# A change to a kernel

A Trainium2 kernel in Tile for eight cores. Each change is traced through the code before it is run; then its result is given, and at the end why.

## The inputs

From the reference program:

~~~python
kernel_name = 'mk_seq_preln_d1_jaxref_r8_a8c573'
_drawn_inputs = setup_float32
def setup_float32(seed: int=0):
    np.random.seed(seed)
    _w = jnp.asarray
    def _L0_attn_setup():
        import jax, jax.numpy as jnp
        import numpy as np
        B, T, E, H = (2, 256, 128, 16)
        D = E // H
        key = jax.random.key(0)
        k = jax.random.split(key, 6)
        return {'x': jax.random.normal(k[0], (B, T, E), dtype=jnp.float32), 'w_att_val': jax.random.normal(k[1], (H, D, D), dtype=jnp.float32) * (6.0 / D) ** 0.5, 'wv_w': jax.random.normal(k[2], (E, E), dtype=jnp.float32) * E ** (-0.5), 'wv_b': jnp.zeros((E,), dtype=jnp.float32), 'out_w': jax.random.normal(k[3], (E, E), dtype=jnp.float32) * E ** (-0.5), 'out_b': jnp.zeros((E,), dtype=jnp.float32)}
    _L0_attn_in = _L0_attn_setup()
    def _L0_ffn_setup():
        import jax, jax.numpy as jnp
        import numpy as np
        B, T, C, E, K, CAP, H = (8, 256, 128, 8, 2, 512, 512)
        key = jax.random.key(0)
        ks = jax.random.split(key, 6)
        s = 0.02
        return {'x': jax.random.normal(ks[0], (B, T, C), jnp.float32), 'rw1': s * jax.random.normal(ks[1], (C, H), jnp.float32), 'rb1': jnp.zeros((H,), jnp.float32), 'rw2': s * jax.random.normal(ks[2], (H, E), jnp.float32), 'rb2': jnp.zeros((E,), jnp.float32), 'ew1': s * jax.random.normal(ks[3], (E, C, H), jnp.float32), 'eb1': jnp.zeros((E, H), jnp.float32), 'ew2': s * jax.random.normal(ks[4], (E, H, C), jnp.float32), 'eb2': jnp.zeros((E, C), jnp.float32)}
    _L0_ffn_in = _L0_ffn_setup()
    _d = {'L0_attn_x': _L0_attn_in['x'], 'L0_attn_w_att_val': _L0_attn_in['w_att_val'], 'L0_attn_wv_w': _L0_attn_in['wv_w'], 'L0_attn_wv_b': _L0_attn_in['wv_b'], 'L0_attn_out_w': _L0_attn_in['out_w'], 'L0_attn_out_b': _L0_attn_in['out_b'], 'L0_ffn_rw1': _L0_ffn_in['rw1'], 'L0_ffn_rb1': _L0_ffn_in['rb1'], 'L0_ffn_rw2': _L0_ffn_in['rw2'], 'L0_ffn_rb2': _L0_ffn_in['rb2'], 'L0_ffn_ew1': _L0_ffn_in['ew1'], 'L0_ffn_eb1': _L0_ffn_in['eb1'], 'L0_ffn_ew2': _L0_ffn_in['ew2'], 'L0_ffn_eb2': _L0_ffn_in['eb2']}
    _x0 = _d['L0_attn_x']
    _d['L0_attn_x'] = jax.random.normal(jax.random.fold_in(jax.random.key(0), 1), (8, 512, 128), dtype=_x0.dtype)
    del _x0
    return _d
def setup_float32(seed=0):
    import zlib
    import numpy as np
    out = dict(_drawn_inputs(seed))
    spreads = {'L0_attn_wv_b': (0.0, 0.1),
     'L0_attn_out_b': (0.0, 0.1),
     'L0_ffn_rb1': (0.0, 0.1),
     'L0_ffn_rb2': (0.0, 0.1),
     'L0_ffn_eb1': (0.0, 0.757),
     'L0_ffn_eb2': (0.0, 0.1)}
    factors = {'L0_ffn_ew1': 2.693}
    for name, (base, spread) in spreads.items():
        noise = np.random.default_rng([zlib.crc32(name.encode()), seed]).standard_normal(out[name].shape)
        drawn = base * np.exp(spread * noise) if base else spread * noise
        out[name] = jnp.asarray(drawn.astype(out[name].dtype))
    for name, factor in factors.items():
        out[name] = (out[name] * factor).astype(out[name].dtype)
    return out
def setup_inputs():
    return {k: jnp.asarray(v).astype(jnp.bfloat16) for k, v in setup_float32(0).items()}
~~~

## The kernel

This version passes the check below.

~~~python
import numpy as np
import ml_dtypes
import concourse.bass as bass
import concourse.tile as tile
from concourse import mybir
from concourse.replica_groups import get_dma_mask_from_physical
from concourse.libnrt import CoreAddress, logical_to_physical_core_id
BF = mybir.dt.bfloat16
F32 = mybir.dt.float32
AF = mybir.ActivationFunctionType
OP = mybir.AluOpType
PSUM = bass.MemoryType.PSUM
def input_shard_spec():
    return {"L0_attn_x": (("core_a", "core_b", "hbm"), None, None)}
def kernel(tc, ins, outs):
    nc = tc.nc
    out = outs[0]
    x_d = ins["L0_attn_x"]
    NCH, NH, D, E, NE, HID = 4, 16, 8, 128, 8, 512
    cmat = np.zeros((128, 256), np.float32)
    cmat[:, 0:128] = np.eye(128)
    cmat[:, 128:256] = np.triu(np.ones((128, 128)), 1)
    cmat_d = nc.inline_tensor(cmat.astype(ml_dtypes.bfloat16), name="cmat")
    rk = np.zeros((8, 8, 128), np.float32)
    for p in range(8):
        rk[p, :p, :] = 1.0
    rk_d = nc.inline_tensor(rk, name="rankmask")
    RZ_MIN, RZ_MAX = 1e-30, 1e25
    SCALE = 1.0 / float(np.sqrt(8.0))
    groups = [list(range(8))]
    with (
        tc.tile_pool(name="const", bufs=1) as cp,
        tc.tile_pool(name="pp", bufs=14) as pp,
        tc.tile_pool(name="hp", bufs=4) as hp,
        tc.tile_pool(name="wk", bufs=2) as wk,
        tc.tile_pool(name="sc", bufs=5, space=PSUM) as scp,
        tc.tile_pool(name="zp", bufs=1, space=PSUM) as zp,
        tc.tile_pool(name="mp", bufs=1, space=PSUM) as mp,
        tc.tile_pool(name="op", bufs=1, space=PSUM) as op_,
    ):
        xt = cp.tile([128, NCH, E], BF, name="xt")
        cm = cp.tile([128, 256], BF, name="cm")
        wbd = cp.tile([128, 4, 128], BF, name="wbd")
        wvn = cp.tile([128, 128], BF, name="wvn")
        won = cp.tile([128, 128], BF, name="won")
        wvb = cp.tile([128, 1], BF, name="wvb")
        outb = cp.tile([1, 128], BF, name="outb")
        rb2b = cp.tile([128, NE], BF, name="rb2b")
        wraw = cp.tile([128, 9, HID], BF, name="wraw")
        wlast = cp.tile([128, 9, HID], BF, name="wlast")
        w1 = cp.tile([128, 9, HID], BF, name="w1")
        w2 = cp.tile([128, NE, 4, E], BF, name="w2")
        rw2 = cp.tile([128, 4, NE], BF, name="rw2")
        b2b = cp.tile([128, NE, E], BF, name="b2b")
        rmask = cp.tile([8, 128], F32, name="rmask")
        ident, tri = cm[:, 0:128], cm[:, 128:256]
        rw1_d, ew1_d = ins["L0_ffn_rw1"], ins["L0_ffn_ew1"]
        xpad = cp.tile([128, NCH, NH, 32], BF, name="xpad")
        nc.gpsimd.memset(wbd[:].bitcast(mybir.dt.uint32), 0)
        nc.gpsimd.memset(xpad[:].bitcast(mybir.dt.uint32), 0)
        nc.gpsimd.memset(xpad[:, :, :, 8:9], 1.0)
        nc.sync.dma_start(out=xt[:], in_=x_d.rearrange("b (p c) e -> p (b c) e", c=NCH))
        nc.scalar.dma_start(out=cm[:], in_=cmat_d[:])
        nc.scalar.dma_start(out=wvn[:], in_=ins["L0_attn_wv_w"][:, :])
        watt = ins["L0_attn_w_att_val"].rearrange("(g j) d e -> j d g e", j=4)
        for j in range(4):
            nc.sync.dma_start(out=wbd[32 * j:32 * j + 8, :, 32 * j:32 * j + 8], in_=watt[j])
        nc.sync.dma_start(out=won[:], in_=ins["L0_attn_out_w"][:, :])
        nc.sync.dma_start(out=wvb[:], in_=ins["L0_attn_wv_b"].rearrange("(p o) -> p o", o=1))
        nc.sync.dma_start(out=outb[:], in_=ins["L0_attn_out_b"].rearrange("(o e) -> o e", o=1))
        nc.sync.dma_start(out=wraw[:, 0, :], in_=rw1_d[:, :])
        nc.sync.dma_start(out=wlast[:, 0, :], in_=rw1_d[127:128, :].broadcast_to([128, HID]))
        nc.sync.dma_start(out=wraw[:, 1:9, :], in_=ew1_d.rearrange("e c h -> c e h"))
        nc.sync.dma_start(
            out=wlast[:, 1:9, :],
            in_=ew1_d[:, 127:128, :].rearrange("e c h -> c e h").broadcast_to([128, NE, HID]),
        )
        nc.sync.dma_start(out=rw2[:], in_=ins["L0_ffn_rw2"].rearrange("(j p) e -> p j e", p=128))
        nc.sync.dma_start(
            out=rb2b[:], in_=ins["L0_ffn_rb2"].rearrange("(o e) -> o e", o=1).broadcast_to([128, NE]))
        nc.sync.dma_start(out=w2[:], in_=ins["L0_ffn_ew2"].rearrange("e (j p) c -> p e j c", p=128))
        nc.sync.dma_start(
            out=b2b[:],
            in_=ins["L0_ffn_eb2"].rearrange("(o e) c -> o e c", o=1).broadcast_to([128, NE, E]),
        )
        nc.sync.dma_start(out=w1[127:128, 0, :], in_=ins["L0_ffn_rb1"].rearrange("(o h) -> o h", o=1))
        nc.sync.dma_start(out=w1[127:128, 1:9, :], in_=ins["L0_ffn_eb1"].rearrange("(o e) h -> o e h", o=1))
        pid = nc.sync.partition_id()
        nc.sync.dma_start(out=rmask[:], in_=rk_d[bass.ds(pid, 1)].rearrange("o r m -> (o r) m"))
        cnt_sb = cp.tile([1, 8], F32, name="cnt_sb")
        cnt_all = cp.tile([8, 8], F32, name="cnt_all")
        mine = [cp.tile([128, E], BF, name=f"mine{c}") for c in range(NCH)]
        fin = [cp.tile([128, 8, E], BF, name=f"fin{c}") for c in range(NCH)]
        dgs = [cp.tile([128, NE, 128], BF, name=f"dg{c}") for c in range(NCH)]
        ones_row = cp.tile([1, 128], BF, name="ones_row")
        ones_col = cp.tile([128, 1], BF, name="ones_col")
        eps = cp.tile([128, 1], F32, name="eps")
        vaug = cp.tile([128, NCH, NH, 9], BF, name="vaug")
        x2 = [cp.tile([128, 128], BF, name=f"x2_{i}") for i in range(2)]
        wz = cp.tile([128, 512], BF, name="wz")
        nc.vector.memset(wz[:], 0.0)
        nc.vector.memset(eps[:], 1e-5)
        mhalf = cp.tile([128, 1], F32, name="mhalf")
        nc.vector.memset(mhalf[:], -0.5)
        nc.vector.memset(ones_row[:], 1.0)
        nc.vector.memset(ones_col[:], 1.0)
        nc.gpsimd.memset(vaug[:, :, :, 8:9], 1.0)
        for i in range(2):
            nc.gpsimd.memset(x2[i][:, 127:128], 1.0)
        nc.scalar.preload_act_table_set("natural_log_exp_and_others")
        with tc.collective(replica_groups=groups, sems=5, shared_outs=[cnt_all[:]] + [f[:] for f in fin]) as cc, tc.manual_schedule():
            s_cnt, *s_fin = cc.sems
            st = wk.tile([128, NCH, 6], F32, name="st")
            mv = wk.tile([128, NCH, 2], F32, name="mv")
            for c in range(NCH):
                nc.vector.bn_stats(out=st[:, c, :], in_=xt[:, c, :])
            for c in range(NCH):
                nc.vector.bn_aggr(out=mv[:, c, :], in_=st[:, c, :])
            lnv = wk.tile([128, NCH], F32, name="lnv")
            rstd = wk.tile([128, NCH], F32, name="rstd")
            nc.scalar.activation(lnv[:], mv[:, :, 1], AF.Ln, bias=eps[:])
            nc.scalar.activation(rstd[:], lnv[:], AF.Exp, scale=-0.5)
            xn = cp.tile([128, NCH, E], BF, name="xn")
            for c in range(NCH):
                nc.vector.tensor_scalar(
                    out=xpad[:, c, :, 0:8], in0=xt[:, c, :].rearrange("p (h d) -> p h d", d=8),
                    scalar1=mv[:, c, 0:1], scalar2=rstd[:, c:c + 1], op0=OP.subtract, op1=OP.mult,
                )
            def norm_x(c):
                nc.vector.tensor_scalar(
                    out=xn[:, c, :], in0=xt[:, c, :], scalar1=mv[:, c, 0:1], scalar2=rstd[:, c:c + 1],
                    op0=OP.subtract, op1=OP.mult,
                )
            xg = cp.tile([128, 4, 512], BF, name="xg")
            xw = cp.tile([128, 4, 512], BF, name="xw")
            wvT = cp.tile([128, 128], BF, name="wvT")
            woT = cp.tile([128, 128], BF, name="woT")
            xT = cp.tile([128, 512], BF, name="xT")
            xres = cp.tile([128, NCH, E], F32, name="xres")
            cb = cp.tile([128, 128], F32, name="cb")
            x1 = cp.tile([128, NCH, E], F32, name="x1")
            x2T = cp.tile([128, NCH, 128], BF, name="x2T")
            yall = cp.tile([128, NCH, NE, E], BF, name="yall")
            mask = cp.tile([128, NCH, NE], BF, name="mask")
            gate = cp.tile([128, NCH, NE], F32, name="gate")
            lsa = cp.tile([128, NCH, NE], F32, name="lsa")
            mxa = cp.tile([128, NCH, NE], F32, name="mxa")
            ob = op_.tile([128, 512], F32, name="o")
            o_r = ob[:, 0:144].rearrange("p (h d) -> p h d", d=9)
            hop_a = ob[:, 144:208].bitcast(BF)
            hop_b = ob[:, 256:384]
            hop_c = ob[:, 384:392]
            def warm(n):
                t = mp.tile([128, 512], F32, name="m")
                for _ in range(n):
                    nc.tensor.matmul(t[:], lhsT=wz[:, 0:128], rhs=wz[:], start=True, stop=True)
            def group_t(g, t):
                for c in range(NCH):
                    nc.tensor.transpose(t[:, 128 * c:128 * c + 128], xpad[:, c, 4 * g:4 * g + 4, :], ident)
                nc.vector.tensor_copy(out=xg[:, g, :], in_=t)
            def xw_chunk(c, g0, g1, pool, name, act):
                t = pool.tile([128, 4, 128], F32, name=name)
                for g in range(g0, g1):
                    nc.tensor.matmul(
                        t[:, g, :], lhsT=wbd[:, g, :], rhs=xg[:, g, 128 * c:128 * c + 128], start=True, stop=True)
                gs, cs = slice(g0, g1), slice(128 * c, 128 * c + 128)
                if act:
                    nc.scalar.activation(xw[:, gs, cs], t[:, gs, :], AF.Copy)
                else:
                    nc.vector.tensor_copy(out=xw[:, gs, cs], in_=t[:, gs, :])
            pss, pts = {}, {}
            def burst(p):
                c, g = divmod(p, 4)
                for j in range(4):
                    pss[4 * p + j] = scp.tile([128, 4, 128], F32, name="s")
                for js in ((0, 0), (1, 0), (2, 0), (0, 1), (1, 1), (2, 1), (0, 2), (1, 2), (2, 2), (3, 0),
                           (0, 3), (1, 3), (2, 3), (3, 1), (3, 2), (3, 3)):
                    j, s = js
                    nc.tensor.matmul(
                        pss[4 * p + j][:, s, :],
                        lhsT=xg[32 * j:32 * j + 32, g, 128 * s:128 * s + 128],
                        rhs=xw[32 * j:32 * j + 32, g, 128 * c:128 * c + 128],
                        start=True, stop=True,
                    )
            def expo(m):
                pt = pts[m] = pp.tile([128, 4, 128], BF, name="p")
                nc.scalar.activation(pt[:], pss.pop(m)[:], AF.Exp, scale=SCALE)
            def pv(m):
                h = m % 16
                pt = pts.pop(m)
                for s in range(4):
                    nc.tensor.matmul(
                        o_r[:, h, :], lhsT=pt[:, s, :], rhs=vaug[:, s, h, :], start=(s == 0), stop=(s == 3))
            okt = cp.tile([128, NCH, NH], BF, name="okt")
            flag = cp.tile([1, 1], mybir.dt.int32, name="flag")
            def post(c):
                rz = wk.tile([128, NH, 1], F32, name="rz")
                nc.vector.reciprocal(out=rz[:], in_=o_r[:, :, 8:9])
                big = wk.tile([128, NH], F32, name="big")
                nc.gpsimd.tensor_scalar(out=big[:], in0=rz[:, :, 0], scalar1=RZ_MIN, scalar2=None, op0=OP.is_ge)
                nc.gpsimd.tensor_scalar(out=okt[:, c, :], in0=rz[:, :, 0], scalar1=RZ_MAX, scalar2=None, op0=OP.is_le)
                nc.gpsimd.tensor_tensor(out=okt[:, c, :], in0=okt[:, c, :], in1=big[:], op=OP.mult)
                on = wk.tile([128, NH, 8], BF, name="on")
                nc.vector.tensor_tensor(out=on[:], in0=o_r[:, :, 0:8], in1=rz[:].broadcast_to([128, NH, 8]), op=OP.mult)
                yield
                nc.tensor.transpose(hop_a, on[:].rearrange("p h d -> p (h d)"), ident)
                oT = wk.tile([128, 128], BF, name="oT")
                nc.vector.tensor_copy(out=oT[:], in_=hop_a)
                yield
                nc.tensor.matmul(hop_b, lhsT=oT[:], rhs=woT[:], start=True, stop=True)
                nc.vector.tensor_tensor(out=x1[:, c, :], in0=hop_b, in1=xres[:, c, :], op=OP.add)
                st2 = wk.tile([128, 6], F32, name="st2")
                mv2 = wk.tile([128, 2], F32, name="mv2")
                nc.vector.bn_stats(out=st2[:], in_=x1[:, c, :])
                nc.vector.bn_aggr(out=mv2[:], in_=st2[:])
                nc.vector.tensor_scalar(out=mv2[:, 1:2], in0=mv2[:, 1:2], scalar1=1e-5, scalar2=None, op0=OP.add)
                yield
                r2 = wk.tile([128, 1], F32, name="r2")
                nc.gpsimd.tensor_tensor(out=r2[:], in0=mv2[:, 1:2], in1=mhalf[:], op=OP.pow)
                xx = x2[c % 2]
                nc.vector.tensor_scalar(
                    out=xx[:, 0:127], in0=x1[:, c, 0:127], scalar1=mv2[:, 0:1], scalar2=r2[:],
                    op0=OP.subtract, op1=OP.mult,
                )
                yield
                nc.tensor.transpose(hop_a, xx[:], ident)
                nc.vector.tensor_copy(out=x2T[:, c, :], in_=hop_a)
                yield
                hr = wk.tile([128, 4, 128], BF, name="hr")
                if c < 3:
                    z = zp.tile([128, 4, 128], F32, name="z")
                    for j in range(4):
                        nc.tensor.matmul(z[:, j, :], lhsT=w1[:, 0, 128 * j:128 * j + 128], rhs=x2T[:, c, :], start=True, stop=True)
                    nc.vector.tensor_scalar(out=hr[:], in0=z[:], scalar1=0.0, scalar2=None, op0=OP.max)
                else:
                    for q in range(2):
                        z = scp.tile([128, 2, 128], F32, name="s")
                        for j in range(2):
                            jj = 2 * q + j
                            nc.tensor.matmul(z[:, j, :], lhsT=w1[:, 0, 128 * jj:128 * jj + 128], rhs=x2T[:, c, :], start=True, stop=True)
                        if q == 0:
                            nc.vector.tensor_scalar(out=hr[:, 0:2, :], in0=z[:], scalar1=0.0, scalar2=None, op0=OP.max)
                        else:
                            nc.scalar.activation(hr[:, 2:4, :], z[:], AF.Relu)
                yield
                for j in range(4):
                    nc.tensor.matmul(hop_c, lhsT=hr[:, j, :], rhs=rw2[:, j, :], start=(j == 0), stop=(j == 3))
                ls = lsa[:, c, :]
                nc.vector.tensor_tensor(out=ls, in0=hop_c, in1=rb2b[:], op=OP.add)
                mx = mxa[:, c, :]
                nc.vector.max(out=mx, in_=ls)
                nc.vector.tensor_scalar(out=mask[:, c, :], in0=ls, scalar1=mx[:, 1:2], scalar2=None, op0=OP.is_ge)
            def gates():
                df = wk.tile([128, NCH, NE], F32, name="df")
                nc.gpsimd.tensor_tensor(
                    out=df[:], in0=lsa[:], in1=mxa[:, :, 0:1].broadcast_to([128, NCH, NE]), op=OP.subtract)
                ex = wk.tile([128, NCH, NE], F32, name="ex")
                nc.scalar.activation(ex[:], df[:], AF.Exp)
                eg = wk.tile([128, NCH, NE], F32, name="eg")
                nc.gpsimd.tensor_tensor(out=eg[:], in0=ex[:], in1=mask[:], op=OP.mult)
                sm = wk.tile([128, NCH, 1], F32, name="sm")
                nc.vector.reduce_sum(out=sm[:], in_=eg[:], axis=mybir.AxisListType.X)
                rs = wk.tile([128, NCH, 1], F32, name="rs")
                nc.vector.reciprocal(out=rs[:], in_=sm[:])
                nc.gpsimd.tensor_tensor(
                    out=gate[:], in0=eg[:], in1=rs[:].broadcast_to([128, NCH, NE]), op=OP.mult)
            def at(t, c):
                return t[:, bass.ds(c, 1), :].rearrange("p a b -> p (a b)")
            def safe_chunk(c, hidden):
                on = wk.tile([128, NH, 8], BF, name="on")
                mxp = wk.tile([128, 128], BF, name="mxp")
                nc.vector.memset(mxp[:], 0.0)
                cs = bass.ds(c * 128, 128)
                with tc.For_i(0, 4, 1) as g:
                    gx = wk.tile([128, 512], BF, name="gx")
                    gw = wk.tile([128, 128], BF, name="gw")
                    nc.vector.tensor_copy(out=gx[:], in_=at(xg, g))
                    nc.vector.tensor_copy(out=gw[:], in_=xw[:, bass.ds(g, 1), cs].rearrange("p a b -> p (a b)"))
                    for j in range(4):
                        js = slice(32 * j, 32 * j + 32)
                        t = scp.tile([128, 512], F32, name="s")
                        nc.tensor.matmul(t[:], lhsT=gw[js, :], rhs=gx[js, :], start=True, stop=True)
                        nc.vector.reduce_max(out=mxp[:, 32 * j + 8:32 * j + 9], in_=t[:], axis=mybir.AxisListType.X)
                    t = scp.tile([128, 128], BF, name="s")
                    nc.tensor.transpose(t[:], mxp[:], ident)
                    xs = wk.tile([128, 128], BF, name="xs")
                    nc.vector.tensor_tensor(out=xs[:], in0=gw[:], in1=t[:], op=OP.subtract)
                    po = scp.tile([128, 4, 9], F32, name="s")
                    for j in range(4):
                        js = slice(32 * j, 32 * j + 32)
                        t = scp.tile([128, 4, 128], F32, name="s")
                        for s in range(4):
                            nc.tensor.matmul(
                                t[:, s, :], lhsT=gx[js, 128 * s:128 * s + 128], rhs=xs[js, :],
                                start=True, stop=True)
                        pt = pp.tile([128, 4, 128], BF, name="p")
                        nc.scalar.activation(pt[:], t[:], AF.Exp, scale=SCALE)
                        for s in range(4):
                            nc.tensor.matmul(
                                po[:, j, :], lhsT=pt[:, s, :], rhs=at(vaug[:, s], 4 * g + j),
                                start=(s == 0), stop=(s == 3))
                    rz = wk.tile([128, 4, 1], F32, name="rz4")
                    nc.vector.reciprocal(out=rz[:], in_=po[:, :, 8:9])
                    nc.vector.tensor_tensor(
                        out=on[:, bass.ds(4 * g, 4), :], in0=po[:, :, 0:8], in1=rz[:].broadcast_to([128, 4, 8]), op=OP.mult)
                t = scp.tile([128, 128], BF, name="s")
                nc.tensor.transpose(t[:], on[:].rearrange("p h d -> p (h d)"), ident)
                oT = wk.tile([128, 128], BF, name="oT")
                nc.vector.tensor_copy(out=oT[:], in_=t[:])
                t = scp.tile([128, 128], F32, name="s")
                nc.tensor.matmul(t[:], lhsT=oT[:], rhs=woT[:], start=True, stop=True)
                xc = wk.tile([128, 128], F32, name="xc")
                nc.vector.tensor_tensor(out=xc[:], in0=t[:], in1=at(xres, c), op=OP.add)
                nc.vector.tensor_copy(out=at(x1, c), in_=xc[:])
                st2 = wk.tile([128, 6], F32, name="st2")
                mv2 = wk.tile([128, 2], F32, name="mv2")
                nc.vector.bn_stats(out=st2[:], in_=xc[:])
                nc.vector.bn_aggr(out=mv2[:], in_=st2[:])
                nc.vector.tensor_scalar(out=mv2[:, 1:2], in0=mv2[:, 1:2], scalar1=1e-5, scalar2=None, op0=OP.add)
                r2 = wk.tile([128, 1], F32, name="r2")
                nc.gpsimd.tensor_tensor(out=r2[:], in0=mv2[:, 1:2], in1=mhalf[:], op=OP.pow)
                nc.vector.tensor_scalar(
                    out=x2[0][:, 0:127], in0=xc[:, 0:127], scalar1=mv2[:, 0:1], scalar2=r2[:],
                    op0=OP.subtract, op1=OP.mult,
                )
                t = scp.tile([128, 128], BF, name="s")
                nc.tensor.transpose(t[:], x2[0][:], ident)
                xcT = wk.tile([128, 128], BF, name="xcT")
                nc.vector.tensor_copy(out=xcT[:], in_=t[:])
                nc.vector.tensor_copy(out=at(x2T, c), in_=xcT[:])
                hh = hp.tile([128, 4, 128], BF, name="h")
                hidden(hh, w1[:, 0, :], xcT[:])
                t = scp.tile([128, NE], F32, name="s")
                for j in range(4):
                    nc.tensor.matmul(t[:], lhsT=hh[:, j, :], rhs=rw2[:, j, :], start=(j == 0), stop=(j == 3))
                ls = wk.tile([128, NE], F32, name="ls")
                mx = wk.tile([128, NE], F32, name="mx")
                nc.vector.tensor_tensor(out=ls[:], in0=t[:], in1=rb2b[:], op=OP.add)
                nc.vector.max(out=mx[:], in_=ls[:])
                nc.vector.tensor_copy(out=at(lsa, c), in_=ls[:])
                nc.vector.tensor_copy(out=at(mxa, c), in_=mx[:])
                nc.vector.tensor_scalar(out=at(mask, c), in0=ls[:], scalar1=mx[:, 1:2], scalar2=None, op0=OP.is_ge)
                with tc.For_i(0, NE, 1) as e:
                    hh = hp.tile([128, 4, 128], BF, name="h")
                    hidden(hh, at(w1, e + 1), xcT[:])
                    t = scp.tile([128, E], F32, name="s")
                    for j in range(4):
                        nc.tensor.matmul(
                            t[:], lhsT=hh[:, j, :], rhs=at(w2[:, :, j], e), start=(j == 0), stop=(j == 3))
                    nc.vector.tensor_tensor(
                        out=at(yall[:].rearrange("p c e f -> p (c e) f"), c * 8 + e), in0=t[:], in1=at(b2b, e), op=OP.add)
            def safe(n1, n2):
                def hidden(hh, w, xT_):
                    z = scp.tile([128, 4, 128], F32, name="s")
                    for j in range(4):
                        nc.tensor.matmul(z[:, j, :], lhsT=w[:, 128 * j:128 * j + 128], rhs=xT_, start=True, stop=True)
                    nc.vector.tensor_scalar(out=hh[:], in0=z[:], scalar1=0.0, scalar2=None, op0=OP.max)
                with tc.For_i(0, NCH, 1) as c:
                    safe_chunk(c, hidden)
                for i in range(n2 // 4 * 4, n1):
                    c, e = divmod(i, 8)
                    hh = hhs[i] if i >= n2 else hp.tile([128, 4, 128], BF, name="h")
                    hidden(hh, w1[:, 1 + e, :], x2T[:, c, :])
                    if i < n2:
                        hhs[i] = hh
                        l2(i, None, None)
            hhs, ys = {}, {}
            zs = {}
            yq = []
            def l1(i, pool, name, nw=0):
                c, e = divmod(i, 8)
                z = zs[i] = pool.tile([128, 4, 128], F32, name=name)
                for _ in range(nw):
                    nc.tensor.matmul(z[:, 0:3, :], lhsT=wz[:, 0:128], rhs=wz[:, 0:384], start=True, stop=True)
                for j in range(4):
                    nc.tensor.matmul(z[:, j, :], lhsT=w1[:, 1 + e, 128 * j:128 * j + 128], rhs=x2T[:, c, :], start=True, stop=True)
            def relu(i, act):
                hh = hhs[i] = hp.tile([128, 4, 128], BF, name="h")
                if act:
                    nc.scalar.activation(hh[:], zs.pop(i)[:], AF.Relu)
                else:
                    nc.vector.tensor_scalar(out=hh[:], in0=zs.pop(i)[:], scalar1=0.0, scalar2=None, op0=OP.max)
            def l2(i, pool, name):
                c, e = divmod(i, 8)
                if e % 4 == 0 and pool:
                    ys[c] = pool.tile([128, 4, E], F32, name=name)
                hh = hhs.pop(i)
                for j in range(4):
                    nc.tensor.matmul(ys[c][:, e % 4, :], lhsT=hh[:, j, :], rhs=w2[:, e, j, :], start=(j == 0), stop=(j == 3))
                if e % 4 == 3:
                    yq.append((c, e, ys[c]))
            def yevac():
                while yq:
                    c, e, y = yq.pop(0)
                    nc.vector.tensor_tensor(out=yall[:, c, e - 3:e + 1, :], in0=y[:], in1=b2b[:, e - 3:e + 1, :], op=OP.add)
            warm(8)
            twv = ob[:, 0:128].bitcast(BF)
            nc.tensor.transpose(twv[:, 0:128], wvn[:], ident)
            nc.tensor.transpose(twv[:, 128:256], won[:], ident)
            nc.vector.tensor_copy(out=wvT[:], in_=twv[:, 0:128])
            nc.vector.tensor_copy(out=woT[:], in_=twv[:, 128:256])
            group_t(0, scp.tile([128, 512], BF, name="s")[:])
            norm_x(0)
            xw_chunk(0, 0, 1, scp, "s", True)
            group_t(1, mp.tile([128, 512], BF, name="m")[:])
            burst(0)
            expo(0)
            xw_chunk(0, 1, 2, mp, "m", False)
            expo(1)
            tw = zp.tile([128, 512], F32, name="z")
            def warm_z(n):
                for _ in range(n):
                    nc.tensor.matmul(tw[:], lhsT=wz[:, 0:128], rhs=wz[:], start=True, stop=True)
            warm_z(1)
            group_t(2, mp.tile([128, 512], BF, name="m")[:])
            group_t(3, ob[:, 128:384].bitcast(BF))
            warm_z(1)
            norm_x(1)
            norm_x(2)
            norm_x(3)
            burst(1)
            xw_chunk(0, 2, 4, mp, "m", False)
            t = zp.tile([128, 512], BF, name="z")
            for c in range(NCH):
                nc.tensor.transpose(t[:, 128 * c:128 * c + 128], xn[:, c, :], ident)
            nc.vector.tensor_copy(out=xT[:], in_=t[:])
            tw = zp.tile([128, 512], F32, name="z")
            warm_z(1)
            expo(2)
            expo(3)
            expo(4)
            expo(5)
            burst(2)
            t = mp.tile([128, NCH, NH, 8], F32, name="m")
            for c in range(NCH):
                nc.tensor.matmul(t[:, c, :, :], lhsT=xT[:, 128 * c:128 * c + 128], rhs=wvT[:], start=True, stop=True)
            nc.vector.tensor_copy(out=vaug[:, :, :, 0:8], in_=t[:])
            warm_z(2)
            def fold(i, eng):
                eng.tensor_tensor(
                    out=w1[0:127, i, :], in0=wraw[0:127, i, :], in1=wlast[0:127, i, :], op=OP.subtract)
            fold(0, nc.gpsimd)
            def setup_res():
                t = mp.tile([128, 128], F32, name="m")
                nc.tensor.matmul(t[:], lhsT=wvb[:].broadcast_to([128, 128]), rhs=woT[:], start=True, stop=False)
                nc.tensor.matmul(t[:], lhsT=ones_row[:], rhs=outb[:], start=False, stop=True)
                nc.vector.tensor_copy(out=cb[:], in_=t[:])
                for c in range(NCH):
                    nc.gpsimd.tensor_tensor(out=xres[:, c, :], in0=xt[:, c, :], in1=cb[:], op=OP.add)
                for i in (2, 4, 6):
                    fold(i, nc.gpsimd)
                for c in range(NCH):
                    nc.gpsimd.memset(fin[c][:].bitcast(mybir.dt.uint32), 0)
            HOPS = (2, 4, 5, 10, 11, 14)
            gens = {}
            n1 = n2 = 0
            due = {}
            def hops(m, only):
                for c in list(gens):
                    d = m - 16 * (c + 1)
                    if d in HOPS and not only:
                        next(gens[c], None)
            for m in range(5, 64):
                j, p = m % 4, m // 4
                hops(m, True)
                if m + 1 < 64:
                    expo(m + 1)
                if j == 1 and 2 < p + 1 < 16:
                    burst(p + 1)
                if m == 9:
                    for i in range(8):
                        pv(i)
                elif m > 9 and j in (0, 2):
                    pv(m - 2)
                    pv(m - 1)
                if m >= 16 and m % 16 == 0:
                    gens[m // 16 - 1] = post(m // 16 - 1)
                    next(gens[m // 16 - 1])
                hops(m, False)
                for i in due.pop(m, ()):
                    relu(i, False)
                yevac()
                if m in (15, 19, 21, 23, 25):
                    fold({15: 1, 19: 3, 21: 5, 23: 7, 25: 8}[m], nc.vector)
                if m == 11:
                    setup_res()
                if m in (10, 14, 18):
                    xw_chunk((m - 10) // 4 + 1, 0, 4, zp, "z", False)
                if 6 < m < 31 and j != 1 and m not in (10, 11, 14, 18, 27):
                    warm(1)
                if j == 2 and n2 < n1 - 1:
                    l2(n2, mp, "m")
                    n2 += 1
                if j == 3 and m % 16 != 11 and 16 * (n1 // 8 + 1) + 15 <= m:
                    l1(n1, zp, "z", 1)
                    due.setdefault(min(63, m + 1), []).append(n1)
                    n1 += 1
            for i in due.pop(63, ()):
                relu(i, False)
            gen = post(3)
            pv(62)
            pv(63)
            next(gen)
            ybank = 0
            def start_unit(act):
                nonlocal n1
                l1(n1, scp, "s")
                relu(n1, act)
                n1 += 1
            def end_unit():
                nonlocal n2, ybank
                if n2 % 4 == 0:
                    ybank ^= 1
                l2(n2, *((zp, "z") if ybank else (mp, "m")))
                n2 += 1
            start_unit(True)
            while n2 < n1 - 1:
                end_unit()
            def count_ok():
                t = ob[0:1, 408:472]
                nc.tensor.matmul(t, lhsT=ones_col[:], rhs=okt[:].rearrange("p c h -> p (c h)"), start=True, stop=True)
                nc.vector.reduce_sum(out=nok[:], in_=t, axis=mybir.AxisListType.X)
                nc.vector.tensor_copy(out=flag[:], in_=nok[:])
            nok = wk.tile([1, 1], F32, name="nok")
            step = 0
            for n, flush in ((1, False), (3, True), (1, False), (1, False), (1, True), (0, False)):
                next(gen, None)
                step += 1
                if step == 3:
                    count_ok()
                for i in range(n):
                    if n1 < 24:
                        start_unit(True)
                        if i == 0 and flush:
                            yevac()
                        end_unit()
            yevac()
            unsafe = nc.values_load(flag[0:1, 0:1])
            with tc.If(unsafe != 128 * NCH * NH, preferred_fallthrough_block=True):
                safe(n1, n2)
            cps = ob[0:1, 400:408]
            for c in range(NCH):
                nc.tensor.matmul(cps, lhsT=ones_col[:], rhs=mask[:, c, :], start=(c == 0), stop=(c == 3))
            nc.vector.tensor_copy(out=cnt_sb[:], in_=cps)
            gates()
            inc = cc.remote_dma_broadcast_einops(cnt_all[:], cnt_sb[:], remote_sem=s_cnt, repeat="R p c -> S (R p) c")
            cc.wait_inc(s_cnt, inc, acquire=[cnt_all[:]])
            po = ob[:, 0:32].rearrange("p (c e) -> p c e", e=8)
            for cq in range(NCH):
                nc.tensor.matmul(
                    po, lhsT=tri, rhs=mask[:, cq:cq + 1, :].broadcast_to([128, NCH, NE]), start=(cq == 0), stop=False,
                )
            for cq in range(NCH):
                for c in range(cq + 1, NCH):
                    nc.tensor.matmul(po[:, c, :], lhsT=ident, rhs=mask[:, cq, :], start=False, stop=False)
            while n2 < 32:
                if n1 < 32:
                    start_unit(n1 % 2 == 0)
                if n1 - n2 > 2 or n1 == 32:
                    end_unit()
                    yevac()
            nc.tensor.matmul(
                po, lhsT=rmask[:], rhs=cnt_all[:].unsqueeze(1).broadcast_to([8, NCH, NE]), start=False, stop=True)
            gk = wk.tile([128, NCH, NE], F32, name="gk")
            nc.vector.scalar_tensor_tensor(out=gk[:], in0=po, scalar=512.0, in1=gate[:], op0=OP.is_lt, op1=OP.mult)
            pfs = {}
            for c in range(NCH + 1):
                if c < NCH:
                    dg = dgs[c]
                    for e in range(NE):
                        if e % 8 in (2, 5, 7):
                            nc.scalar.activation(dg[:, e, :], ident, AF.Copy, scale=gk[:, c, e:e + 1])
                        else:
                            nc.vector.tensor_scalar(out=dg[:, e, :], in0=ident, scalar1=gk[:, c, e:e + 1], scalar2=None, op0=OP.mult)
                    ps = pfs[c] = scp.tile([128, E], F32, name="s")
                    for e in range(NE):
                        nc.tensor.matmul(ps[:], lhsT=dg[:, e, :], rhs=yall[:, c, e, :], start=(e == 0), stop=(e == NE - 1))
                if c:
                    nc.vector.tensor_tensor(out=mine[c - 1][:], in0=pfs[c - 1][:], in1=x1[:, c - 1, :], op=OP.add)
            for arm in tc.SwitchCoreId([mybir.EngineType.Pool], n=128):
                r = arm.logical % 8
                if r == 0:
                    total = 0
                    for q in range(1, 8):
                        sender = logical_to_physical_core_id(arm.logical + q, 0)
                        total += bin(get_dma_mask_from_physical(sender, arm.pa.phys)).count("1")
                    for c in range(NCH):
                        cc.wait_inc(s_fin[c], total, acquire=[fin[c][:]])
                else:
                    tp = logical_to_physical_core_id(arm.logical - r, 0)
                    tgt = CoreAddress.from_physical(tp)
                    for c in range(NCH):
                        cc.remote_dma(
                            fin[c][:, r, :], mine[c][:], remote_sem=s_fin[c],
                            pid=tgt.pnc, routing_id=tgt.rid,
                            dma_engine_mask=get_dma_mask_from_physical(arm.pa.phys, tp),
                        )
            ov = out.rearrange("b (p c) e -> p b c e", c=NCH)
            for c in range(NCH):
                nc.scalar.dma_start(out=ov[:, 0, c, :], in_=mine[c][:])
            for c in range(NCH):
                nc.sync.dma_start(out=ov[:, 1:8, c, :], in_=fin[c][:, 1:8, :])
~~~

## The check

Each version is built for the chip and then run in the instruction-level simulator with its race detector on. The run must end, and the outputs must be finite and agree with the reference within bounds. A version can fail by a data race, a semaphore race, a deadlock, NaN or inf, wrong values, a read of memory that it has not written, or a refusal by the build. The simulator fills memory that was never written with NaN and refuses most reads of bytes that still belong to an earlier tile. Tile gives a tile its slot at its first write; tiles of one tag take their slots in the order in which the code first writes them, while other ready work may be reordered; a deadlock over slots is found when the kernel is built. The race detector takes semaphore waits and drains, with what follows from them, as order. Queue order serves between TensorE's matmuls and transposes, except in the row-tile case below; on another engine it does not order a compute instruction's write after an earlier compute instruction's read, whatever the distance. It also counts as data races, when nothing orders them, two engines on one PSUM bank and 32-partition quadrant, reads included; two matmuls from different row tiles of one tiling mode into one bank and quadrant; and two Pool instructions in which different Q7 cores both read or both write the same 16 partitions, the cores being counted from each operand's start partition. A wait on an engine's compute instruction covers its earlier compute instructions. Most reads of SBUF or PSUM bytes last written under another tensor's name are refused, padding included.

## Change 1, to the kernel above

~~~diff
--- before.py
+++ after.py
@@ -193,13 +193,14 @@
                         o_r[:, h, :], lhsT=pt[:, s, :], rhs=vaug[:, s, h, :], start=(s == 0), stop=(s == 3))
             okt = cp.tile([128, NCH, NH], BF, name="okt")
             flag = cp.tile([1, 1], mybir.dt.int32, name="flag")
+            lnt = {}
             def post(c):
                 rz = wk.tile([128, NH, 1], F32, name="rz")
                 nc.vector.reciprocal(out=rz[:], in_=o_r[:, :, 8:9])
                 big = wk.tile([128, NH], F32, name="big")
                 nc.gpsimd.tensor_scalar(out=big[:], in0=rz[:, :, 0], scalar1=RZ_MIN, scalar2=None, op0=OP.is_ge)
-                nc.gpsimd.tensor_scalar(out=okt[:, c, :], in0=rz[:, :, 0], scalar1=RZ_MAX, scalar2=None, op0=OP.is_le)
-                nc.gpsimd.tensor_tensor(out=okt[:, c, :], in0=okt[:, c, :], in1=big[:], op=OP.mult)
+                nc.gpsimd.scalar_tensor_tensor(
+                    out=okt[:, c, :], in0=rz[:, :, 0], scalar=RZ_MAX, in1=big[:], op0=OP.is_le, op1=OP.mult)
                 on = wk.tile([128, NH, 8], BF, name="on")
                 nc.vector.tensor_tensor(out=on[:], in0=o_r[:, :, 0:8], in1=rz[:].broadcast_to([128, NH, 8]), op=OP.mult)
                 yield
@@ -210,13 +211,15 @@
                 nc.tensor.matmul(hop_b, lhsT=oT[:], rhs=woT[:], start=True, stop=True)
                 nc.vector.tensor_tensor(out=x1[:, c, :], in0=hop_b, in1=xres[:, c, :], op=OP.add)
                 st2 = wk.tile([128, 6], F32, name="st2")
-                mv2 = wk.tile([128, 2], F32, name="mv2")
+                mv2 = lnt["mv2"] = wk.tile([128, 2], F32, name="mv2")
                 nc.vector.bn_stats(out=st2[:], in_=x1[:, c, :])
                 nc.vector.bn_aggr(out=mv2[:], in_=st2[:])
                 nc.vector.tensor_scalar(out=mv2[:, 1:2], in0=mv2[:, 1:2], scalar1=1e-5, scalar2=None, op0=OP.add)
                 yield
-                r2 = wk.tile([128, 1], F32, name="r2")
+                r2 = lnt["r2"] = wk.tile([128, 1], F32, name="r2")
                 nc.gpsimd.tensor_tensor(out=r2[:], in0=mv2[:, 1:2], in1=mhalf[:], op=OP.pow)
+                if c == 3:
+                    yield
                 xx = x2[c % 2]
                 nc.vector.tensor_scalar(
                     out=xx[:, 0:127], in0=x1[:, c, 0:127], scalar1=mv2[:, 0:1], scalar2=r2[:],
@@ -313,11 +316,11 @@
                 nc.vector.tensor_tensor(out=xc[:], in0=t[:], in1=at(xres, c), op=OP.add)
                 nc.vector.tensor_copy(out=at(x1, c), in_=xc[:])
                 st2 = wk.tile([128, 6], F32, name="st2")
-                mv2 = wk.tile([128, 2], F32, name="mv2")
+                mv2 = lnt["mv2"]
                 nc.vector.bn_stats(out=st2[:], in_=xc[:])
                 nc.vector.bn_aggr(out=mv2[:], in_=st2[:])
                 nc.vector.tensor_scalar(out=mv2[:, 1:2], in0=mv2[:, 1:2], scalar1=1e-5, scalar2=None, op0=OP.add)
-                r2 = wk.tile([128, 1], F32, name="r2")
+                r2 = lnt["r2"]
                 nc.gpsimd.tensor_tensor(out=r2[:], in0=mv2[:, 1:2], in1=mhalf[:], op=OP.pow)
                 nc.vector.tensor_scalar(
                     out=x2[0][:, 0:127], in0=xc[:, 0:127], scalar1=mv2[:, 0:1], scalar2=r2[:],
@@ -357,13 +360,15 @@
                     nc.vector.tensor_scalar(out=hh[:], in0=z[:], scalar1=0.0, scalar2=None, op0=OP.max)
                 with tc.For_i(0, NCH, 1) as c:
                     safe_chunk(c, hidden)
-                for i in range(n2 // 4 * 4, n1):
-                    c, e = divmod(i, 8)
-                    hh = hhs[i] if i >= n2 else hp.tile([128, 4, 128], BF, name="h")
+                begun = [(c, e, y) for c, e3, y in yq for e in range(e3 - 3, e3 + 1)]
+                begun += [(i // 8, i % 8, ys[i // 8]) for i in range(n2 // 4 * 4, n2)]
+                begun += [(i // 8, i % 8, None) for i in range(n2, n1)]
+                for c, e, y in begun:
+                    hh = hp.tile([128, 4, 128], BF, name="h") if y else hhs[8 * c + e]
                     hidden(hh, w1[:, 1 + e, :], x2T[:, c, :])
-                    if i < n2:
-                        hhs[i] = hh
-                        l2(i, None, None)
+                    if y:
+                        for j in range(4):
+                            nc.tensor.matmul(y[:, e % 4, :], lhsT=hh[:, j, :], rhs=w2[:, e, j, :], start=(j == 0), stop=(j == 3))
             hhs, ys = {}, {}
             zs = {}
             yq = []
@@ -382,7 +387,7 @@
                     nc.vector.tensor_scalar(out=hh[:], in0=zs.pop(i)[:], scalar1=0.0, scalar2=None, op0=OP.max)
             def l2(i, pool, name):
                 c, e = divmod(i, 8)
-                if e % 4 == 0 and pool:
+                if e % 4 == 0:
                     ys[c] = pool.tile([128, 4, E], F32, name=name)
                 hh = hhs.pop(i)
                 for j in range(4):
@@ -519,25 +524,30 @@
             def count_ok():
                 t = ob[0:1, 408:472]
                 nc.tensor.matmul(t, lhsT=ones_col[:], rhs=okt[:].rearrange("p c h -> p (c h)"), start=True, stop=True)
-                nc.vector.reduce_sum(out=nok[:], in_=t, axis=mybir.AxisListType.X)
-                nc.vector.tensor_copy(out=flag[:], in_=nok[:])
-            nok = wk.tile([1, 1], F32, name="nok")
-            step = 0
-            for n, flush in ((1, False), (3, True), (1, False), (1, False), (1, True), (0, False)):
-                next(gen, None)
-                step += 1
-                if step == 3:
-                    count_ok()
+                nc.vector.reduce_sum(out=flag[:], in_=t, axis=mybir.AxisListType.X)
+            def units(n, flush):
                 for i in range(n):
                     if n1 < 24:
                         start_unit(True)
                         if i == 0 and flush:
                             yevac()
                         end_unit()
-            yevac()
+            next(gen)
+            units(1, False)
+            next(gen)
+            count_ok()
+            units(2, True)
+            next(gen)
             unsafe = nc.values_load(flag[0:1, 0:1])
             with tc.If(unsafe != 128 * NCH * NH, preferred_fallthrough_block=True):
                 safe(n1, n2)
+            next(gen)
+            units(2, False)
+            next(gen)
+            units(1, False)
+            next(gen)
+            units(1, True)
+            next(gen, None)
             cps = ob[0:1, 400:408]
             for c in range(NCH):
                 nc.tensor.matmul(cps, lhsT=ones_col[:], rhs=mask[:, c, :], start=(c == 0), stop=(c == 3))
~~~

### Trace

1. The hunks, in order.
 - `post`: two Pool ops on `okt` become one `scalar_tensor_tensor`. `mv2` and `r2` are also kept in `lnt`, and a yield is added for `c == 3`.
 - `safe_chunk`: writes `lnt["mv2"]` and `lnt["r2"]` in place of new `wk` tiles.
 - `safe`: replays a `begun` list built from `yq` and `ys`.
 - `l2`: loses its `and pool` test.
 - `count_ok`: reduces PSUM straight into int32 `flag`; `nok` goes.
 - Tail: the loop over `(n, flush)` is unrolled, and the `If` moves between two hops of `post(3)`.

2. Pool op. `in0=rz[:, :, 0]` is `[128, 16]` fp32 in SBUF, `big` is `[128, 16]` fp32, and the output `okt[:, c, :]` is bf16 in SBUF. No operand is in PSUM. All operands start at partition 0, so each core reads only the partitions that the same core wrote into `big`, and Tile adds the wait. The value is (rz <= 1e25) * big, the old product. `okt` is now written once instead of written, read and rewritten.

3. Does the generator still reach its end? For `c == 3` the yields come after `on`, `oT`, the `mv2` add, `r2`, `xx`, `x2T` and `hr`, seven in all. The first `next(gen)` after `pv(63)` reaches 1. The tail calls then reach 2, 3 and 4, then the `If`, then 5, 6 and 7, and `next(gen, None)` finishes the mask. For `c < 3` there are six yields: one call at creation and six `HOPS` still run to the end.

4. Counters. In the main loop `l1` runs at m = 31, 35, 39, 47, 51, 55 and 63 (43 and 59 skipped), so `n1 = 7`. `l2` runs at m = 38, 42, 50, 54 and 58, so `n2 = 5`. `start_unit` makes n1 = 8, and the while makes n2 = 7.
 - `units(1, False)`: l1(8), then l2(7), which queues `(0, 7, ys[0])`; n1 = 9, n2 = 8.
 - `units(2, True)`: l1(9), yevac empties the queue, l2(8) opens `ys[1]` in `zp` with ybank 1, then l1(10) and l2(9); n1 = 11, n2 = 10.
 - At the `If`, `yq` is empty.
 - Afterwards `units(2, False)` gives l2(10) and l2(11) and queues `(1, 3)`. `units(1, False)` opens the `mp` tile with l2(12). `units(1, True)` evacuates `zp` before l2(13). The end is n1 = 15, n2 = 14.
 The old tuples add to 7 units, and 1+2+2+1+1 is also 7. n2 = 16 next asks for the `zp` slot, already evacuated; `mp` is evacuated after l2(15) by the `yevac` in the last while. No slot cycle appears.

5. Is the replay list right? `safe(11, 10)` gives no item from `yq`, then `(1, 0, ys[1])`, `(1, 1, ys[1])` and `(1, 2, None)`. The first two take an `h` slot, and `hhs[10]` holds one of the four. The third overwrites `hhs[10]`, which `relu` filled. The matmuls rewrite columns 0 and 1 of `ys[1]`, each a complete start-to-stop group. The Trainium skill's PSUM page says `first_mm` clears bits and not data, so the finished neighbour column keeps its values. Every remaining `l2` call passes a pool, so dropping `and pool` changes nothing.

6. Can the relocated `If` leave stale chunk-3 state? On entry `lnt` holds `post(3)`'s `mv2` and `r2`, both already written. If the branch runs, the last trip c = 3 leaves chunk 3's statistics there, and `at(x1, c)` holds the corrected `x1`. The hop after it reads `x1[:, 3]`, `mv2` and `r2` into `x2[1]`, then rebuilds `x2T`, logits and mask. `safe_chunk` uses `x2[0]`, whose last outside use was `post(2)`. If the branch is skipped, `post(3)` writes `x2T[:, 3]` before any unit with i >= 24 reads it. Names and bytes agree on both paths, so the suspicion falls.

7. Are slots free at the `If`? The `scp` tiles of l1 units are consumed by `relu`, the scores by `expo`, and `post(3)`'s own `s` tiles come later. `on`, `oT` and `st2` of `post(3)` have had their last reads. `mv2` and `r2` stay live, but nothing inside the branch now asks for those tags. That closes the slot question.

8. `count_ok` moved one hop earlier, after `hop_b` is read. It needs `okt` of all four chunks; chunk 3's was issued in the first segment of `post(3)`. Its output is `ob[0:1, 408:472]`, columns apart from `hop_a`, `hop_b` and `hop_c`. No accumulation group is open in that bank: `hop_b` stopped and `hop_c` starts later. All are views of the one tile `ob`, and Tile serializes same-bank pairs of two engines within a tensor.

9. `reduce_sum` from 64 fp32 PSUM values into int32 `flag`. Each value is at most 128 and the sum is 8192; the Trainium skill's VectorE page says arithmetic is fp32, with integers exact below 2^24, so the value is exact. The output is SBUF, 4 bytes, one partition. Would the builder object to an integer accumulating output? The output is as wide as fp32, so it is not narrow, but the builder's test is not printed; the Trainium skill does not say. `flag` is written under its own name before `values_load`, and the comparison with 128*4*16 = 8192 is unchanged.

10. Python scope: `units` only reads `n1`, and `start_unit` and `end_unit` carry `nonlocal`. `step` and `nok` have no remaining use. `if y` tests a tile against None, and a tile is an ordinary object.

11. Weighing. The control-flow move is consistent on counters, slots, names and both branches. The riskiest new access is the read of `mv2` and `r2` after the `If`; it is closed by `lnt` naming the very tiles that the branch rewrites last for c = 3. What remains open is the int32 reduction at build. The forecast is that the version passes, with a build refusal as the chief alternative.

Verdict before the run: it passes the check (chance of passing: 68 in 100).

### Result

The version was refused by the build.

~~~text
ValueError: I-542: Engine Pool is invalid for TensorScalarPtr instruction. Must be DVE. A scalar_tensor_tensor runs only on the Vector engine (DVE), and the compiler refuses the program. Use nc.vector.scalar_tensor_tensor
~~~

## Trying a fix

The message says that a `scalar_tensor_tensor` was issued on Pool and that this instruction runs only on the Vector engine. The change brings in one such call, in `post`: `nc.gpsimd.scalar_tensor_tensor(` with `op0=OP.is_le, op1=OP.mult` into `okt[:, c, :]`. It replaced a Pool `tensor_scalar` and a Pool `tensor_tensor`, both forms that the passing version builds. Step 2 of the trace examined its operands and values, not whether Pool has the instruction. The other printed `scalar_tensor_tensor`, which writes `gk`, is already on `nc.vector`. A repair that keeps the fused form has to supply an engine that accepts it. Moving this one call to `nc.vector` keeps the single write of `okt`; splitting it on Pool would undo the fusion. `big` can stay on Pool, since its `tensor_scalar` builds there.

~~~diff
--- before.py
+++ after.py
@@ -200,5 +200,5 @@
                 big = wk.tile([128, NH], F32, name="big")
                 nc.gpsimd.tensor_scalar(out=big[:], in0=rz[:, :, 0], scalar1=RZ_MIN, scalar2=None, op0=OP.is_ge)
-                nc.gpsimd.scalar_tensor_tensor(
+                nc.vector.scalar_tensor_tensor(
                     out=okt[:, c, :], in0=rz[:, :, 0], scalar=RZ_MAX, in1=big[:], op0=OP.is_le, op1=OP.mult)
                 on = wk.tile([128, NH, 8], BF, name="on")
~~~

The fused call gets the engine that the message names, with the same operands and value. Both tensor inputs are in SBUF and start at partition 0. The Vector engine now waits for Pool's `big`, which depends only on `rz`, so no cycle arises, and Tile supplies that wait and the one before `count_ok`. The chief risk is a second refusal that this one hid, at the `reduce_sum` into int32 `flag`; the moved `If` looks consistent. A pass is somewhat more likely than not. Chance of passing: 66 in 100.

The patched version was refused by the build.

~~~text
ValueError: Not accumulating in float32! This might be a precision bug. Fix or silence `with nc.allow_low_precision(reason=...):`
~~~

### A second try, on top of the first

The first fault is gone: the Pool message no longer appears, and a second fault that it hid now shows. The new message refuses an accumulation whose result is not float32, and names no line. The likely one is in `count_ok`, where the change wrote `nc.vector.reduce_sum(out=flag[:], in_=t, ...)` with `flag` declared `mybir.dt.int32`. It is the one sum whose output dtype the change altered; the passing version summed into F32 `nok` and copied that to `flag`, and the `reduce_sum` into F32 `sm` in `gates` is untouched. That 8192 is exact does not matter, since the test goes by dtype. A repair can supply a float32 sum and a separate conversion, so `nok` and its `tensor_copy` return, now inside `count_ok`. Silencing the message with `allow_low_precision` would only step round the check.

~~~diff
--- before.py
+++ after.py
@@ -525,5 +525,7 @@
                 t = ob[0:1, 408:472]
                 nc.tensor.matmul(t, lhsT=ones_col[:], rhs=okt[:].rearrange("p c h -> p (c h)"), start=True, stop=True)
-                nc.vector.reduce_sum(out=flag[:], in_=t, axis=mybir.AxisListType.X)
+                nok = wk.tile([1, 1], F32, name="nok")
+                nc.vector.reduce_sum(out=nok[:], in_=t, axis=mybir.AxisListType.X)
+                nc.vector.tensor_copy(out=flag[:], in_=nok[:])
             def units(n, flush):
                 for i in range(n):
~~~

The sum and the conversion are again the pair that the passing version builds, and 8192 is exact in float32 and int32. `nok` is requested once, from the same pool as before, so the space total does not grow, and `flag` is still written before `values_load`. The remaining risk is a fault in the moved `If`, such as a race or a slot wait around `post(3)`; the counters n1 = 11, n2 = 10 and the replay list hold, so a pass is likely. Chance of passing: 84 in 100.

The patched version passed the check.

The run confirms that both refusals are gone, and the version that passes contains the moved `If` and its replay list; whether the branch was taken in that run is not printed. The second message named no line, but this patch alters only that sum, so the run places the fault there. The patched version was not run on a chip. Each patch cures its fault: `okt` keeps its fused single write, now on the Vector engine, and the sum is float32 again. Given up are the fused operation's place on Pool and the direct reduction into `flag`, with `nok` back. No other printed place needs mending.

## Why change 1 failed

Two build rules decide the case, and both come from the messages. The first goes by engine and opcode: the fused instruction exists for the Vector engine alone, so shapes, dtypes and memory play no part. Before the change these lines were safe because Pool formed the product with two `tensor_scalar` calls and one `tensor_tensor`.

The second goes by the dtype of the accumulated result: the output of a `reduce_sum` must be float32 unless low precision is expressly allowed. Exact values do not excuse another dtype. `nok` used to protect the count, since the sum ended in float32 and only the copy converted it to int32. Both rules act at build, so the refusals are certain on every schedule.

On a chip. The build refuses this version, so no program exists and nothing reaches a chip.

The trace in hindsight. Step 2 went wrong. It checked memory, partitions and product, "No operand is in PSUM. All operands start at partition 0", and assumed without checking that Pool has the fused instruction. The printed code gave a warning: every other Pool compute op is a `memset`, `tensor_scalar` or `tensor_tensor`, and the only other `scalar_tensor_tensor` is on `nc.vector`. None of this states the prohibition; the message does. The warning called for an engine check, and the new opcode should have ranked first. Step 11 was therefore wrong to leave only the int32 reduction open, and its forecast of a pass was false.

Step 9 rightly left the int32 `reduce_sum` open at build, and step 11 named a build refusal as the chief alternative. The second run bore that doubt out. The exactness that step 9 proved could not settle it, because the build goes by dtype.

The recount of steps 3 and 4 holds: seven yields, n1 = 11 and n2 = 10 at the `If`, and 15 and 14 at the end.

To carry over. When a change fuses two Pool operations into one `scalar_tensor_tensor`, check first that the engine accepts that instruction, before its operands and values; here the message allows it on the Vector engine only. When a change drops a float32 intermediate from a sum, check the dtype of the result as well: unless low precision is expressly allowed, the build refuses a `reduce_sum` whose output is not float32, even where every value is exact.
